# Adjacency-masked attention of normalised rows over 4096 keys with residual output

A Trainium2 kernel in raw Bass, and a series of changes to it. Each change is traced through the code, then its result is given.

The kernel walks 256 steps, one score tile of 128 rows by 512 keys per step, in 16 passes of two row blocks each. The first passes are unrolled, the middle ones run in a `Fori` loop, and the last pass and the trailing steps are unrolled again. While one block is scored, the next blocks are prepared by `pb` and `pc`: rows are loaded into `xq`, normalised, split into fp16 halves in `row`, transposed into `ho`, projected, and transposed again into `qT`. In the early steps the vector engine also builds key combinations in the PSUM tile `XF`, and the sync engine stores them to `kt`; from pass 2 on they serve Strassen-style products for two key groups. Sync, Pool, tensor, scalar and vector each run their own stream, and only counted semaphores order them.

## The inputs

The reference program's inputs, by name, type and shape:

~~~text
x: float32 [4096, 512]
adj: float32 [4096, 4096]
L0_gnn_key: float32 [4096, 512]
L0_gnn_value: float32 [4096, 512]
L0_gnn_Wq: float32 [512, 512]
L0_gnn_bq: float32 [512]
L0_gnn_Wk: float32 [512, 512]
L0_gnn_bk: float32 [512]
L0_gnn_Wv: float32 [512, 512]
L0_gnn_bv: float32 [512]
L0_gnn_Wm: float32 [512, 512]
L0_gnn_bm: float32 [512]
~~~

## The kernel

This version passes the check below. Parts that the changes do not touch are left out, as marked.

~~~python
import concourse.bass as bass
from concourse import mybir
from contextlib import ExitStack
def adjacency_attention(nc, x, adj, key, value, Wq, bq, Wk, bk, Wv, bv, Wm, bm, out):
    fp32 = mybir.dt.float32
    fp16 = mybir.dt.float16
    bf16 = mybir.dt.bfloat16
    i32 = mybir.dt.int32
    ALU = mybir.AluOpType
    ACT = mybir.ActivationFunctionType
    X = mybir.AxisListType.X
    ABSMAX = bass.bass_isa.ReduceOp.absmax
    P = 128
    N, D = x.shape
    M = key.shape[0]
    ND = D // P
    CW = 512
    CM = CW // P
    NC = M // CW
    NB = N // P
    STEPS = NB * NC
    PASS = 2 * NC
    NPASS = STEPS // PASS
    LAG_P = 9
    LAG_V = 11
    NPAIR = NC // 2
    ADJ_SLOTS = 2
    EPS = 1e-5
    ROOT = float(N) ** 0.5
    TOP = 8192.0
    TOPQ = TOP / 2
    PSCALE = 16384.0
    EXPONENT = 0x7F800000
    assert ROOT == 64.0 and NC == 8 and N % (2 * P) == 0 and M % CW == 0 and D == 4 * P
    ctx = ExitStack()
    with ctx:
        def sb(name, shape, dt=fp32):
            return ctx.enter_context(nc.sbuf_tensor(name, shape, dt))
        def sem(name):
            return ctx.enter_context(nc.semaphore(name))
# ... lines 41 to 57 left out
        EARLY = {"bqc": ND, "bkc": ND, "bvc": ND, "ksum": NC, "vsum": NC + 2, "wmax": 5, "wpart": 2 * ND, "bdot": ND + 1}
        SMALL = {"ast": 7, "vb": 8, "bn": 6, "mv": 2, "rstd": 3, "qst": 6, "qfirst": 6, "rsum": 3}
# ... lines 60 to 63 left out
        def small_of(name, table, kept):
            at = sum(list(table.values())[:list(table).index(name)]) + (P if kept is early else 0)
            return kept[:, at:at + table[name]]
# ... lines 67 to 70 left out
        FACTORS = ["B11", "B21", "B22", "T1", "T2", "T3", "T4"]
        kt = nc.dram_tensor("key_factors", [len(FACTORS), P, 4 * CW], fp16, kind="Internal")
# ... lines 73 to 81 left out
        def bank(name):
            return ctx.enter_context(nc.psum_tensor(name, [P, 512], fp32))
        S = [bank("S0"), bank("S1")]
        R = ctx.enter_context(nc.psum_tensor("R", [P, 4, 512], fp32))
        W, O, M0 = [R[:, 0, :], bank("W1")], [R[:, 1, :], R[:, 2, :]], R[:, 3, :]
        M1 = bank("M1")
        z0, z1 = Zbuf[:, 0, :], Zbuf[:, 1, :]
        def weight(z, at):
            return z[:, at:at + ND * D].rearrange("p (k d) -> p k d", k=ND)
        Wq_sb, Wk_sb = weight(z0, 0), weight(z0, ND * D)
# ... lines 92 to 99 left out
        FIRST_KEYS, ADJ_TURN = 2, 5
        FILLS = ["A"] * ND
# ... lines 102 to 104 left out
        RING = [W[0], O[0], O[1], M0]
        ROUND = {0: [W[0], O[0], O[1], S[0]], 1: [W[0], O[0], O[1], S[0]], 2: [W[0], O[0], O[1], S[1]]}
        B_BANKS = [M1, W[0], O[1], M0]
        def bank_of(n):
            if FILLS[n] == "B":
                return B_BANKS[n - FILLS.index("B")]
            return ROUND.get(n // ND, RING)[n % ND]
        def pair_of_banks(n):
            h = 1 if FILLS[n] == "B" else n % ND // 2
            return R[:, 2 * h:2 * h + 2, :].rearrange("p b n -> p (b n)")
        def last_in_bank(n):
            return max((k for k in range(n) if bank_of(k) is bank_of(n)), default=None)
        def read_by_act(n):
            return FILLS[n] == "Wm^T"
        def reads(n, by_act):
            return sum(read_by_act(k) == by_act for k in range(n + 1))
        def last_fill(what):
            return max(n for n, f in enumerate(FILLS) if f == what)
        V_SQUARES = [0, 0, 0, 1, 2, 3, 4, 6, 10]
        V_TILES = [0] * 10 + [4 * n for n in range(1, 9)]
# ... lines 125 to 130 left out
        HS = 512.0
        def k_stage(g):
            return Kbuf[:, g * 2048:(g + 1) * 2048].rearrange("p (j d) -> p j d", j=CM)
        def k_pair(g, half, s, n=1):
            at = (g * 2 + half) * ND * CW + s * CW
            return Kbuf[:, :].bitcast(fp16)[:, at:at + n * CW]
        V_PARTS = [(g * CM, CM) for g in range(NC - 1)] + [(M // P - 4, 2), (M // P - 2, 1), (M // P - 1, 1)]
        WM_STEP, SUM_STEP, BIAS_STEP, B_STEPS, B_OUT = 6, 7, 10, {7: 0, 8: 1, 9: 2, 10: 3}, (10, 11)
        VB_LARGEST, VB_SCALES = 8, 9
        V_LOADS = [(2,), (3,), (4, 5), (6, 7, 8, 9)]
        def v_stage(j, n=1):
            if j >= M // P - 2:
                return (xr, osb)[j - (M // P - 2)][:, :]
            return Vbuf[:, (j + 2) * D:(j + 2 + n) * D]
        def v_pair(j, half):
            at = (2 * j + half) * D
            return Vbuf[:, :].bitcast(fp16)[:, at:at + D]
        FIRST_ORDER, SECOND_ORDER = [0, 1, 2, 3, 4, 5, 7, 6], [6, 7, 0, 1, 2, 3, 4, 5]
        ONE, TWO = 7, 6
        def group_at(i, j):
            if isinstance(i, int) and i + j // PASS <= 0:
                return j % NC
            return (FIRST_ORDER if j % PASS < NC else SECOND_ORDER)[j % NC]
        def tile_of(i, j):
            g = group_at(i, j)
            return Zbuf[:, j // NC % 2, g * CW:(g + 1) * CW]
        def ring(q, h, s):
            at = (NC - 2) * 2 * ND * CW + (q * 4 + h * 2 + s) * CW
            return Kbuf[:, :].bitcast(fp16)[:, at:at + CW]
        def ring_slot(q):
            at = (NC - 2) * 2 * ND * CW + q * 4 * CW
            return Kbuf[:, :].bitcast(fp16)[:, at:at + 4 * CW]
        SUM_U, SUM_W = Zbuf[:, 1, ONE * CW:(ONE + 1) * CW], Zbuf[:, 1, TWO * CW:(TWO + 1) * CW]
        FULL_1, FULL_2 = Zbuf[:, 1, TWO * CW:(TWO + 1) * CW], Zbuf[:, 1, ONE * CW:(ONE + 1) * CW]
        mixes = Zbuf[:, 0, (NC - 2) * CW:NC * CW]
        qS = Zbuf[:, 1, 0:2 * CW].bitcast(fp16).rearrange("p (h s n) -> p h s n", h=2, s=2 * ND)
        UNIT, MAKE_STEP = NC - 2, 19
        XF = W[0]
        CHAIN = {"T1": 3, "T2": 2, "T4": 2, "T3": 3}
        PIECES = [(t, s) for s in range(2) for t in CHAIN]
        def chain_before(m):
            return sum(CHAIN[t] for t, _ in PIECES[:m])
        def top_bank(what):
            return {"A": W[1], "VB": O[0]}.get(what, M1)
        def blk(ap, s):
            return ap[:, s * P:(s + 1) * P]
# ... lines 177 to 252 left out
        Q_SMALL = 5
        TOPS = {"A": 1, "K0": 2, "K1": 3, "K2": 4, "K3": 5, "VB": 6}
        KPAIRS = {"K0": (0, 1), "K1": (1, 2), "K2": (2, 3), "K3": (3, 4)}
        def wait(eng, s, v):
            if not (isinstance(v, int) and v <= 0):
                eng.wait_ge(s, v)
        class Step:
            def __init__(self, i, j):
# ... lines 261 to 266 left out
                self.has_max = t >= 1 and (not late or t - 1 < STEPS)
                self.has_P = t >= LAG_P and (not late or t - LAG_P < STEPS)
                self.has_V = t >= LAG_V and (not late or t - LAG_V < STEPS)
                self.i = i
                if fixed and self.t < NC:
                    self.pb, self.pc = 1, self.t - 1
                elif fixed and self.t < 14:
                    self.pb, self.pc = 2, self.t - NC
                elif fixed and self.t < 21:
                    self.pb, self.pc = 3, self.t - 14
                elif self.c >= 5:
                    self.pb, self.pc = self.b + 2, self.c - 5
                else:
                    self.pb, self.pc = self.b + 1, self.c + 3
                self.n = self.pb + 1
                self.has_prep = not late or self.pb < NB
# ... lines 283 to 291 left out
                self.splits_q = self.pc == 4
                self.g = group_at(i, j)
                self.in_slot = NC * (j // NC) + self.g if fixed and i == 1 else j
                self.strassen = self.has_scores and (not fixed or i >= 2)
                self.unit = j - UNIT if self.strassen and UNIT <= j < UNIT + 4 else None
                self.unit_before = 3 * (i - 2)
                self.making = self.t - MAKE_STEP if fixed and MAKE_STEP - 1 <= self.t < MAKE_STEP + 2 * len(PIECES) else None
                self.adj_n = (PASS // ADJ_SLOTS) * i + j // ADJ_SLOTS
        def by_pool(j):
            return j % 4 == 3 and j > 3
        def in_pairs(eng, j):
            n = sum(by_pool(k) == by_pool(j) for k in range(j + 1))
            eng.wait_ge(v_ready2 if by_pool(j) else v_ready, n)
        LAST = LAG_V + 5
        SECOND_ROW = 9
        def second(s):
            u = s.j - LAG_P
            return u % 2 == 1 and not (isinstance(s.t, int) and s.t - LAG_P < SECOND_ROW)
        def spare(u):
            return isinstance(u, int) and u >= STEPS - NC and u // 2 % 2 == 0
        def spares(u):
            return sum(spare(k) for k in range(u % 2, u, 2)) if isinstance(u, int) else 0
        def slot_of(u, turn):
            if spare(u):
                return adjb[:, turn, :].bitcast(fp16).rearrange("p (h m n) -> p h m n", h=2, m=CM)
            return pT[:, turn, :, :, :]
        def landed(eng, u, turn, before):
            if spare(u):
                wait(eng, pT_spare[turn], 16 * (spares(u) + before))
            else:
                wait(eng, pT_in[turn], 16 * (u // 2 - spares(u) + before))
        def last_out(s):
            return isinstance(s.t, int) and s.b - 2 == NB - 1
        def rows_p(s):
            if spare(s.t - LAG_P):
                return qT[:, (s.j - LAG_P) % 2, :, :, :].rearrange("p h s n -> p h (s n)")
            return osb[:, :].bitcast(fp16).rearrange("p (h n) -> p h n", h=2) if second(s) else ph[:, :, :]
        FIRST = 3
        def run(engine, step):
            for i in range(FIRST):
                for j in range(PASS):
                    step(Step(i, j))
            with engine.Fori(FIRST, NPASS - 1) as i:
                for j in range(PASS):
                    step(Step(i, j))
            for j in range(PASS):
                step(Step(NPASS - 1, j))
            for j in range(LAST):
                step(Step(NPASS, j))
        block = ctx.enter_context(nc.Block())
        @block.sync
        def _(sp):
            def load_adj(b, c, slot):
                sp.dma_start(adjb[:, slot, :], adj[bass.ds(b * P, P), c * CW:(c + 1) * CW])\
                    .then_inc(adj_in[slot], 16)
# ... lines 347 to 353 left out
            for g in range(NC):
                if g == ADJ_TURN:
                    for t in range(ADJ_SLOTS):
                        load_adj(0, t, t)
                sp.dma_start(k_stage(g), kv[g, :, :, :]).then_inc(k_in[g], 16)
            def load_factor(what, q):
                sp.dma_start(ring_slot(q), kt[FACTORS.index(what), :, :]).then_inc(kr_in[q], 16)
            def h_T(s):
                wait(sp, h_split, s.n - 1)
                sp.sem_inc(split_seen, 1)
                wait(sp, outp_done, s.n - 4)
                sp.sem_inc(slot_seen, 1)
                sp.dma_start_transpose(ho[:, :, :, :].rearrange("p h s n -> p (h s) n"), row[:, :, :].rearrange("p h d -> p (h d)"))\
                    .then_inc(h_in, 16)
            def load_values(parts):
                for g in parts:
                    j, m = V_PARTS[g]
                    sp.dma_start(v_stage(j, m).rearrange("p (j d) -> p j d", j=m), vv[:, j:j + m, :]).then_inc(v_in[g], 16)
            sp.dma_start(Wm_sb, Wm.rearrange("(k p) d -> p k d", p=P)).then_inc(m_in, 16)
            sp.dma_start(Wv_sb, Wv.rearrange("(p k) d -> p k d", k=ND)).then_inc(wv_in, 16)
            load_values([0, 1])
            sp.wait_ge(dot_done, 1)
            sp.dma_start(xq[:, :], x[P:2 * P, :]).then_inc(x_in, 16)
            sp.dma_start(obias[:, :], bm.partition_broadcast(P)).then_inc(bm_in, 16)
            def step(s):
                rows = row[:, :, :].rearrange("p h d -> p (h d)")
                if s.pc == 2 and s.has_prep and not (isinstance(s.t, int) and s.t < PASS):
                    h_T(s)
                if s.unit == 0:
                    wait(sp, unit_mm, s.unit_before + 1)
                    load_factor("B22", 0)
                    sp.wait_ge(kt_stored, 16 * 2 * len(PIECES))
                    wait(sp, unit_mm, s.unit_before + 2)
                    load_factor("T3", 1)
                if s.unit == 1:
                    wait(sp, scores_done, s.t)
                    load_factor("T4", 2)
                if s.has_scores and s.more_adj:
                    wait(sp, z1_ready, s.t + 1)
                    sp.sem_inc(slot_seen, 1)
                    load_adj(s.b + (s.c + ADJ_SLOTS) // NC, group_at(s.i, s.j + ADJ_SLOTS), s.j % ADJ_SLOTS)
                if s.pc == 2 and s.has_prep and isinstance(s.t, int) and s.t < PASS:
                    h_T(s)
                if s.has_P:
                    u = s.j - LAG_P
                    wait(sp, p_lo, s.t - LAG_P + 1)
                    sp.sem_inc(split_seen, 1)
                    turn = s.t - LAG_P
                    if not isinstance(s.t, int) or turn < STEPS - NC:
# ... lines 403 to 409 left out
                if s.c == 4 and s.has_out and not last_out(s):
                    wait(sp, o_split, s.b - 1)
                    sp.sem_inc(split_seen, 1)
                    if s.has_next:
                        wait(sp, qp_done, s.b + 2)
                        sp.sem_inc(slot_seen, 1)
                    sp.dma_start_transpose(ho[:, :, :, :].rearrange("p h s n -> p (h s) n"), rows).then_inc(o_in, 16)
                if s.splits_q and s.has_prep:
                    wait(sp, q_split, s.n - 1)
                    sp.sem_inc(split_seen, 1)
                    wait(sp, scores_done, NC * (s.n - 2))
                    sp.sem_inc(slot_seen, 1)
                    sp.dma_start_transpose(qT[:, 1 - s.p, :, :, :].rearrange("p h s n -> p (h s) n"), rows).then_inc(q_in, 16)
                    if s.more_x:
                        sp.dma_start(xq[:, :], x[bass.ds((s.pb + 1) * P, P), :]).then_inc(x_in, 16)
                first_out = isinstance(s.t, int) and s.b == 2
                if s.c == first_out and s.has_out:
                    o = s.b - 2
                    if first_out:
                        in_pairs(sp, M // P - 2)
                    wait(sp, stored, 16 * o)
                    sp.dma_start(xr[:, :], x[bass.ds(o * P, P), :]).then_inc(x2_in, 16)
                if isinstance(s.t, int) and s.t < len(V_LOADS):
                    load_values(V_LOADS[s.t])
                if s.making is not None:
                    if s.making in (1, 3, 5):
                        factor, g, at = (("B11", ONE, 0), ("B21", ONE, 2), ("B22", TWO, 2))[s.making // 2]
                        src = Kbuf[:, :].bitcast(fp16)[:, g * 2 * ND * CW:(g + 1) * 2 * ND * CW]\
                            .rearrange("p (h n) -> p h n", h=2)[:, :, at * CW:(at + 2) * CW]
                        sp.dma_start(kt[FACTORS.index(factor), :, :].rearrange("p (h n) -> p h n", h=2), src).then_inc(kb_stored, 16)
                    if s.making >= 0:
                        (t, part), half = PIECES[s.making // 2], s.making % 2
                        dst = kt[FACTORS.index(t), :, :].rearrange("p (h s n) -> p h s n", h=2, s=2)
                        sp.wait_ge(kt_lo, s.making + 1)
                        sp.dma_start(dst[:, :, part, half * 256:(half + 1) * 256], tb[:, :, :]).then_inc(kt_stored, 16)
                if s.strassen and s.j < 4:
                    if s.j == 0:
                        sp.wait_ge(kb_stored, 16 * 3)
                        sp.wait_ge(x_step, chain_before(7))
                        wait(sp, scores_done, PASS * (s.i - 1) + UNIT + 4)
                    if s.j == 1:
                        sp.wait_ge(kt_stored, 16 * 10)
                    if s.j == 2:
                        sp.wait_ge(x_step, chain_before(8))
                    if s.j == 3:
                        sp.wait_ge(kt_stored, 16 * 12)
                    load_factor(("B21", "T1", "B11", "T2")[s.j], (2, 3, 0, 1)[s.j])
                if s.c == 7 and s.has_out:
                    o = s.b - 2
                    if last_out(s):
                        for h in range(2):
                            sp.wait_ge(res_ready, o + 1 + h)
                            sp.dma_start(out[o * P:(o + 1) * P, h * 256:(h + 1) * 256], xr[:, h * 256:(h + 1) * 256]).then_inc(stored, 16)
# ... lines 463 to 468 left out
        def _(pool):
# ... lines 470 to 474 left out
            def identity(nth):
                pool.memset(ident[:, :], 0.0).then_inc(ident_ready, 1)
                pool.wait_ge(ident_ready, 2 * nth - 1)
                pool.affine_select(out=ident[:, :], in_=ident[:, :], compare_op=ALU.not_equal, fill=1.0,
                                   base=0, pattern=[[-1, P]], channel_multiplier=1).then_inc(ident_ready, 1)
            identity(1)
            def rstd_of(n):
                wait(pool, stats_ready, n)
                nc.gpsimd.tensor_tensor(rstd[:, 0:1], mv[:, 1:2], eps[:, :], ALU.add).then_inc(var_ready, 1)
                wait(pool, var_ready, n)
                nc.gpsimd.tensor_tensor(rstd[:, 1:2], rstd[:, 0:1], mhalf[:, :], ALU.pow).then_inc(root_ready, 1)
                wait(pool, root_ready, n)
                nc.gpsimd.tensor_tensor(rstd[:, 2:3], rstd[:, 1:2], hscale[:, :], ALU.mult).then_inc(rstd_ready, 1)
# ... lines 488 to 510 left out
            def root_of(what):
                pool.wait_ge(wide_done, TOPS[what])
                nc.gpsimd.tensor_tensor(gmax[0:1, 5:6], gmax[0:1, 2:3] if what == "VB" else gmax[0:1, 6:7], half[0:1, :], ALU.pow)\
                    .then_inc(top_ready, 1)
# ... lines 515 to 532 left out
            def row_mixes(i):
                wait(pool, q_in, 16 * (2 * i + 1))
                wait(pool, p_lo, PASS * (i - 1) + NC + 2)
                for p, full in enumerate((FULL_1, FULL_2)):
                    hi, lo = [qT[:, p, h, :, :].rearrange("p s n -> p (s n)") for h in range(2)]
# ... lines 538 to 542 left out
                nc.gpsimd.tensor_tensor(s3, a11, a21, ALU.subtract)
                wait(pool, s_steps, 4 * (i - 2) + 3)
                nc.gpsimd.tensor_tensor(s2, s1, a11, ALU.subtract).then_inc(s_steps, 1)
                wait(pool, s_steps, 4 * (i - 2) + 4)
                nc.gpsimd.tensor_tensor(s4, a12, s2, ALU.subtract).then_inc(s_made, 1)
            def step(s):
                if s.pc == 0 and s.has_prep and isinstance(s.t, int) and s.t < NC:
                    rstd_of(s.n)
                if isinstance(s.t, int):
                    if s.t == 0:
                        root_of("K2")
                    if s.t == 1:
                        first_row_units(2)
                    if s.t == 2:
                        root_of("K3")
                    if s.t == 3:
                        first_row_units(3)
                    if s.t == VB_LARGEST:
                        root_of("VB")
                if isinstance(s.t, int) and s.t == SUM_STEP:
                    pool.wait_ge(wm_seen, 1)
                    pool.wait_ge(start_act, ND)
                    pool.wait_ge(w_sum, 1)
                    for k in range(ND):
                        weighted_sum(sum_o, term_o, WmT[:, k, :], k, bvc, o_sum)
                if isinstance(s.t, int) and s.t == VB_SCALES:
                    pool.wait_ge(v_small, 4)
                    for j in filter(by_pool, range(M // P)):
                        nc.gpsimd.tensor_scalar(v_stage(j), v_stage(j), v_scale, None, ALU.mult).then_inc(v_scaled, 1)
                for half in range(2):
                    for j in v_tiles(s, half):
                        if by_pool(j):
                            pool.wait_ge(v_hi, j + 1)
                            nc.gpsimd.tensor_tensor(v_pair(j, 1), v_stage(j), v_pair(j, 0), ALU.subtract)\
                                .then_inc(v_ready2, 1)
                if s.pc == 0 and s.has_prep and not (isinstance(s.t, int) and s.t < NC):
                    rstd_of(s.n)
                if isinstance(s.t, int) and s.t == STEPS - PASS:
                    pool.wait_ge(kt_stored, 16 * 2 * len(PIECES))
                    identity(2)
                if s.c == 2 and s.has_out:
                    wait(pool, x2_in, 16 * (s.b - 1))
                    if isinstance(s.t, int) and s.b == 2:
                        pool.wait_ge(bias_read, 1)
                    nc.gpsimd.tensor_tensor(xr[:, :], xr[:, :], obias[:, :], ALU.add).then_inc(xr_ready, 1)
                if s.strassen and s.j == 3:
                    row_mixes(s.i)
            run(pool, step)
        @block.tensor
        def _(pe):
            def split_product(ps, lhs, rhs, start, stop, added=False):
                nc.tensor.matmul(ps, lhs[0], rhs[0], start=start, stop=False, skip_group_check=added)
                nc.tensor.matmul(ps, lhs[0], rhs[1], start=False, stop=False, skip_group_check=added)
                return nc.tensor.matmul(ps, lhs[1], rhs[0], start=False, stop=stop, skip_group_check=added)
            def transpose_x(n):
                wait(pe, xs_ready, n)
                wait(pe, q_ready, n - 1)
                for s in range(ND):
                    last = nc.tensor.transpose(blk(M0, s), blk(xq, s), ident[:, :])
                last.then_inc(xT_done, 1)
            def project_q(n, out_before):
                if isinstance(n, int) and n == 1:
                    pe.wait_ge(hT_ready, 1)
                else:
                    wait(pe, h_in, 16 * (n - 1))
                wait(pe, res_ready, out_before)
                for s in range(ND):
# ... lines 610 to 612 left out
            def transpose_q():
                pe.wait_ge(q_scaled, 1)
                for s in range(ND):
                    last = nc.tensor.transpose(blk(M0, s), blk(qrow, s), ident[:, :])
                last.then_inc(qTp_done, 1)
            def flat_max(what, part, cols):
                pe.wait_ge(part_max, TOPS[what])
                if what == "VB":
                    pe.wait_ge(start_dve, reads(last_fill(NC - 1), False))
                M1 = top_bank(what)
                for c in range(cols):
# ... lines 624 to 643 left out
            def filled(last):
                nonlocal fill
                last.then_inc(start_mm, 1)
                fill += 1
# ... lines 648 to 653 left out
            def product_b(k):
                if k == 0:
                    pe.wait_ge(start_act, ND)
                    pe.wait_ge(wv_in, 16)
                    pe.wait_ge(start_dve, reads(last_fill(NC - 1), False))
                for s in range(ND):
                    last = nc.tensor.matmul(bank_of(fill + s)[:, :], Wv_sb[:, k, s * P:(s + 1) * P], WmT[:, k, :],
# ... lines 661 to 665 left out
            def skip_fill():
                nonlocal fill
                fill += 1
            def transpose_wm():
                pe.wait_ge(m_in, 16)
                wmv = Wm_sb.rearrange("f s (e k) -> f s k e", k=ND)
                for k in range(ND):
# ... lines 673 to 675 left out
                    filled(last)
            def sum_over_partitions(ps, part):
                return nc.tensor.matmul(ps, ones.to_broadcast([P, P]), part, start=True, stop=True)
            def out_bias():
# ... lines 680 to 690 left out
            def unread(n):
                for _ in range(n):
                    nc.tensor.matmul(S[1][:, 0:P], ident[:, :], ident[:, :], start=True, stop=True)
# ... lines 694 to 727 left out
            transpose_q()
            spread_max("K1")
            transpose_key(1)
            pe.wait_ge(w_sum, 1)
            pe.wait_ge(aside_read, 2)
            sum_over_partitions(wrow[:, :], sum_w).then_inc(aside_mm, 1)
            def unit_product(ps, lhs, q, start):
                for f in range(2):
                    last = split_product(ps[:, :], [lhs[:, h, f, :] for h in range(2)], [ring(q, h, f) for h in range(2)],
                                         start and f == 0, f == 1, added=not start)
                return last
            def step(s):
                if s.has_scores:
                    if s.c == 0:
                        if isinstance(s.t, int) and s.t == 0:
                            pe.wait_ge(q_ready, 1)
                        wait(pe, q_in, 16 * s.b)
                    if isinstance(s.t, int) and s.t < NC:
                        pe.wait_ge(start_dve, reads(last_fill(s.t), False))
                    if s.unit is None:
                        wait(pe, z1_ready, s.t - 1)
# ... lines 749 to 752 left out
                    elif s.unit == 0:
                        wait(pe, z1_ready, s.t - 1)
                        wait(pe, kr_in[0], 32 * (s.i - 2) + 16)
                        unit_product(S[s.j % 2], qT[:, 0, :, 0:2, :], 0, True).then_inc(unit_mm, 1)
                        wait(pe, kr_in[1], 32 * (s.i - 2) + 16)
                        wait(pe, s_ready, s.i - 1)
                        unit_product(W[0], qS[:, :, 2:4, :], 1, True).then_inc(unit_mm, 1)
                        wait(pe, kr_in[2], 32 * (s.i - 2) + 16)
                        wait(pe, p1_ready, s.i - 1)
                        unit_product(S[s.j % 2], qT[:, 0, :, 2:4, :], 2, False).then_inc(scores_done, 1)
                    elif s.unit == 1:
                        wait(pe, z1_ready, s.t - 1)
                        wait(pe, kr_in[3], 16 * (s.i - 1))
                        unit_product(S[s.j % 2], qS[:, :, 0:2, :], 3, True).then_inc(unit_mm, 1)
                    elif s.unit == 2:
                        wait(pe, kr_in[1], 32 * (s.i - 1))
                        unit_product(W[0], qS[:, :, 4:6, :], 1, True).then_inc(scores_done, 1)
                    else:
                        wait(pe, z1_ready, s.t)
                        wait(pe, kr_in[2], 32 * (s.i - 1))
                        unit_product(W[0], qT[:, 1, :, 2:4, :], 2, False).then_inc(scores_done, 1)
                if isinstance(s.t, int):
                    if s.t == 0:
# ... lines 776 to 794 left out
                if s.has_V:
# ... lines 796 to 800 left out
                    if jw % NC == 0:
                        wait(pe, o_split, s.b - 2)
                        if isinstance(s.t, int) and s.t < LAG_V + PASS:
                            pe.wait_ge(bias_read, 1)
                            if s.t > LAG_V:
                                pe.wait_ge(start_dve, reads(len(FILLS) - 1, False))
                    if isinstance(s.t, int) and s.t < LAG_V + NC:
                        for m in range(CM):
                            in_pairs(pe, (s.t - LAG_V) * CM + m)
                    for m in range(CM):
                        if s.unit == 1 and m == CM - 1:
                            wait(pe, mixed, 2 * (s.i - 1))
                            wait(pe, kr_in[0], 32 * (s.i - 1))
                            unit_product(S[s.j % 2], qS[:, :, 6:8, :], 0, False).then_inc(scores_done, 1)
                        tile = group_at(s.i, jw) * CM + m
                        last = split_product(O[(jw // NC) % 2][:, :], [slot_of(s.t - LAG_V, jw % 2)[:, h, m, :] for h in range(2)],
# ... lines 817 to 819 left out
                if s.pc == 3 and s.has_prep:
                    if isinstance(s.t, int) and s.t < NC:
                        pe.wait_ge(k_small, 4 * NPAIR)
                    elif isinstance(s.t, int) and s.t < PASS:
                        pe.wait_ge(start_dve, reads(FILLS.index("B"), False))
                    project_q(s.n, s.n - 4)
                if s.c == 3 and s.has_out and last_out(s):
# ... lines 827 to 832 left out
                if s.c == 6 and s.has_out and last_out(s):
                    for h, ps in enumerate((M1, O[1 - s.p])):
                        pe.wait_ge(res_ready, s.b - 2)
                        for f in range(ND):
                            if h == 0 and f % 2 == 0:
                                pe.wait_ge(last_lo, f // 2 + 1)
                            last = split_product(ps[:, 0:256], [ho[:, k, f, :] for k in range(2)],
                                                 [B_sb[:, k, f, h * 256:(h + 1) * 256] for k in range(2)], f == 0, f == ND - 1)
                        last.then_inc(outp_done, 1)
                if s.c == 6 and s.has_out and not last_out(s):
                    wait(pe, o_in, 16 * (s.b - 1))
# ... lines 844 to 846 left out
                    for f in range(ND):
                        last = split_product(M1[:, :], [ho[:, h, f, :] for h in range(2)],
                                             [B_sb[:, h, f, :] for h in range(2)], f == 0, f == ND - 1)
                    last.then_inc(outp_done, 1)
            run(pe, step)
        @block.scalar
        def _(act):
            for n, b in enumerate((bq, bk, bv)):
                act.dma_start(bias_rows[n:n + 1, :], b.rearrange("(a d) -> a d", a=1)).then_inc(b_in, 16)
            def h_T(n, out_before):
                wait(act, xT_done, n)
                wait(act, outp_done, out_before)
                nc.scalar.activation(ho[:, 0, :, :].rearrange("p s n -> p (s n)"), M0[:, :], ACT.Copy).then_inc(h_hi, 1)
            def q_high(n, p):
                wait(act, qTp_done, n)
                nc.scalar.activation(qT[:, p, 0, :, :].rearrange("p s n -> p (s n)"), M0[:, :], ACT.Copy).then_inc(q_hi, 1)
# ... lines 863 to 868 left out
            def high_of_pair(dst, scale):
                nonlocal fill
                nc.scalar.activation(dst, pair_of_banks(fill), ACT.Copy, scale=scale).then_inc(start_hi, 2)
                fill += 2
# ... lines 873 to 904 left out
            def high_b_of(k):
                nonlocal fill
                nc.scalar.activation(B_sb[:, 0, k, :], bank_of(fill)[:, :], ACT.Copy, scale=b_scale).then_inc(start_hi, 1)
                fill += 1
# ... lines 909 to 944 left out
            def step(s):
# ... lines 946 to 1012 left out
                if s.splits_q and s.has_prep:
                    wait(act, q_scaled, s.n)
                    wait(act, h_in, 16 * (s.n - 1))
                    nc.scalar.activation(row[:, 0, :], xq[:, :], ACT.Copy).then_inc(q_hi, 1)
                if isinstance(s.t, int):
                    if s.t in (0, 1):
# ... lines 1019 to 1024 left out
        def _(dve):
            def row_stats(n):
                wait(dve, x_in, 16 * n)
                nc.vector.bn_stats(bn[:, :], xq[:, :]).then_inc(bn_ready, 1)
            def mean_var():
                nc.vector.bn_aggr(mv[:, :], bn[:, :]).then_inc(stats_ready, 1)
            def normalise(n):
                wait(dve, stats_ready, n)
                nc.vector.tensor_scalar(xq[:, :], xq[:, :], mv[:, 0:1], 0.0, ALU.subtract, ALU.max).then_inc(xn_ready, 1)
            def row_dot(n, qst=qst):
                nc.vector.tensor_tensor_reduce(out=xq[:, :], in0=xq[:, :], in1=wrow[:, :], scale=1.0, scalar=0.0, op0=ALU.mult,
                                               op1=ALU.add, accum_out=qst[:, 4:5]).then_inc(dot_done, 1)
# ... lines 1037 to 1056 left out
            def row_mix(n, scale, qst=qst):
                wait(dve, dot_done, n)
                nc.vector.tensor_scalar(qst[:, 5:6], qst[:, 4:5], scale, qk, ALU.mult, ALU.add).then_inc(mix_ready, 1)
# ... lines 1060 to 1074 left out
            def q_low(n, p):
                wait(dve, q_hi, n)
                nc.vector.tensor_tensor(qT[:, p, 1, :, :].rearrange("p s n -> p (s n)"), M0[:, :],
                                        qT[:, p, 0, :, :].rearrange("p s n -> p (s n)"), ALU.subtract).then_inc(q_ready, 1)
# ... lines 1079 to 1110 left out
            def largest_keys(what, a, b):
                nc.vector.tensor_reduce(kst[:, 6, a:b], ksum[:, 2 * a:2 * b].rearrange("p (a b) -> p a b", b=2), X, ALU.max)\
                    .then_inc(part_max, 1)
# ... lines 1114 to 1134 left out
            def low_of_pair(high, low, scale):
# ... lines 1136 to 1139 left out
                fill += 2
            def largest(at, weights):
                for n, w in enumerate(weights):
                    last = nc.vector.tensor_reduce(wmax[:, at + n:at + n + 1], w.rearrange("p k d -> p (k d)"), X,
                                                   ALU.max, apply_absolute_value=True)
                return last
            def widest_product(what, cols):
                widest(what, cols).then_inc(wide_done, 1)
                dve.wait_ge(wide_done, TOPS[what])
                nc.vector.tensor_tensor(gmax[0:1, 4:5], gmax[0:1, 0:1], gmax[0:1, 1:2], ALU.mult).then_inc(top_ready, 1)
# ... lines 1150 to 1203 left out
            def skip_wm():
                nonlocal fill
                fill += ND
            def add_bias():
                dve.wait_ge(bm_in, 16)
                dve.wait_ge(bias_mm, 1)
                nc.vector.tensor_tensor(obias[:, :], O[0][:, :], obias[:, :], ALU.add).then_inc(bias_read, 1)
# ... lines 1211 to 1215 left out
            def make_factor(m):
                t, f = PIECES[m]
                b11, b12, b21, b22 = [[k_pair(g, h, f + at) for h in range(2)] for at in (0, 2) for g in (ONE, TWO)]
                terms = {"T1": [(b12[0], b11[0], ALU.subtract), (None, b12[1], ALU.add), (None, b11[1], ALU.subtract)],
                         "T2": [(b22[0], None, ALU.subtract), (None, b22[1], ALU.add)],
                         "T4": [(b21[0], None, ALU.subtract), (None, b21[1], ALU.add)],
                         "T3": [(b22[0], b12[0], ALU.subtract), (None, b22[1], ALU.add), (None, b12[1], ALU.subtract)]}
                wait(dve, kt_lo, 2 * m)
                for k, (first, second, op) in enumerate(terms[t]):
                    wait(dve, x_step, chain_before(m) + k)
                    nc.vector.tensor_tensor(XF[:, :], XF[:, :] if first is None else first,
                                            XF[:, :] if second is None else second, op).then_inc(x_step, 1)
            def tile_max(s):
                if s.has_max:
                    if not s.has_scores:
                        wait(dve, drop_ready, s.t)
                    q, c = (s.j - 1) // NC % 2, group_at(s.i, s.j - 1)
                    last = tile_of(s.i, s.j - 1)
                    nc.vector.tensor_tensor_reduce(out=last, in0=drop[:, :], in1=last, scale=1.0, scalar=-3.4e38,
                                                   op0=ALU.add, op1=ALU.max, accum_out=cmx[:, q, c:c + 1])\
                        .then_inc(cmax_ready, 1)
                    if s.c == 0:
                        wait(dve, cmax_ready, s.t)
                        nc.vector.tensor_reduce(smx[:, q, 0:NPAIR], cmx[:, q, :].rearrange("p (a b) -> p a b", b=2), X, ALU.max)\
                            .then_inc(rowmax_ready, 1)
                        wait(dve, exp_done, NPAIR * (s.b - 2))
                        nc.vector.tensor_copy(smx[:, q, NPAIR:2 * NPAIR], unit[:, q, :]).then_inc(smax_ready, 1)
                        wait(dve, rowmax_ready, 3 * s.b - 2)
                        nc.vector.tensor_tensor(smx[:, q, 0:NPAIR], smx[:, q, 0:NPAIR], unit[:, q, :], ALU.mult).then_inc(rowmax_ready, 1)
                        wait(dve, rowmax_ready, 3 * s.b - 1)
                        nc.vector.tensor_reduce(smx[:, q, 2 * NPAIR:2 * NPAIR + 1], smx[:, q, 0:NPAIR], X, ALU.max).then_inc(rowmax_ready, 1)
                        wait(dve, rowmax_ready, 3 * s.b)
                        nc.vector.tensor_scalar(smx[:, q, 2 * NPAIR + 1:2 * NPAIR + 2], smx[:, q, 2 * NPAIR:2 * NPAIR + 1], -1.0, None,
                                                ALU.mult).then_inc(smax_ready, 1)
            def step(s):
# ... lines 1251 to 1262 left out
                if s.has_scores:
# ... lines 1264 to 1273 left out
                    wait(dve, adj_in[s.j % ADJ_SLOTS], 16 * (s.adj_n + 1))
                    wait(dve, p_lo, s.t - PASS - s.j + s.in_slot + 1)
                    wait(dve, drop_ready, s.t)
                    shift = rs[:, r, 3, s.g // 2:s.g // 2 + 1]
# ... lines 1278 to 1281 left out
                    else:
                        bank, other = ((S[s.j % 2], SUM_U), (W[0], SUM_W), (W[0], SUM_U))[s.unit - 1]
                        wait(dve, mixed, 2 * (s.i - 1))
                        nc.vector.scalar_tensor_tensor(out=z, in0=bank[:, :], scalar=shift, in1=other,
                                                       op0=ALU.add, op1=ALU.add).then_inc(y_ready, 1)
                        wait(dve, y_ready, s.unit_before + s.unit)
                        nc.vector.tensor_tensor(z, z, adjb[:, s.j % ADJ_SLOTS, :], ALU.mult).then_inc(z1_ready, 1)
                if s.unit != 1:
                    tile_max(s)
                if isinstance(s.t, int):
# ... lines 1292 to 1297 left out
                    if s.t == VB_LARGEST:
                        dve.wait_ge(v_sum, len(V_PARTS))
                        nc.vector.tensor_reduce(wmax[:, 4:5], vsum[:, :], X, ALU.max).then_inc(part_max, 1)
                if s.pc == 0 and s.has_prep:
# ... lines 1302 to 1311 left out
                if s.making is not None and s.making >= 0:
                    dve.wait_ge(kt_hi, s.making + 1)
                    half = s.making % 2
                    nc.vector.tensor_tensor(tb[:, 1, :], XF[:, half * 256:(half + 1) * 256], tb[:, 0, :], ALU.subtract).then_inc(kt_lo, 1)
                if isinstance(s.t, int) and s.t < NC - FIRST_KEYS:
                    key_low(s.t + FIRST_KEYS)
# ... lines 1318 to 1351 left out
                    if s.t == VB_LARGEST:
                        widest_product("VB", 3)
                if s.pc == 0 and s.has_prep:
                    mean_var()
                if s.pc == 1 and s.has_prep:
                    normalise(s.n)
                if s.making is not None and s.making % 2 == 1 and s.making < 2 * len(PIECES) - 2:
                    make_factor((s.making + 1) // 2)
                if s.c == 3 and s.has_out:
                    o, q = s.b - 2, s.p
                    wait(dve, exp_done, NPAIR * (o + 1))
                    nc.vector.tensor_reduce(rsum[:, 0:1], psums[:, q, :], X, ALU.add).then_inc(rsum_ready, 1)
                    wait(dve, rsum_ready, 3 * o + 1)
# ... lines 1365 to 1382 left out
                if s.pc == 1 and s.has_prep:
                    wait(dve, h_hi, s.n)
                    wait(dve, rstd_ready, s.n)
                    nc.vector.scalar_tensor_tensor(out=row[:, 1, :], in0=xq[:, :], scalar=rstd[:, 2:3], in1=row[:, 0, :],
                                                   op0=ALU.mult, op1=ALU.subtract).then_inc(h_split, 1)
                if s.pc == 2 and s.has_prep:
                    wait(dve, h_split, s.n - 1)
                    row_dot(s.n)
                if s.pc == 3 and s.has_prep:
# ... lines 1392 to 1394 left out
                if s.splits_q and s.has_prep:
                    wait(dve, q_hi, s.n)
                    nc.vector.tensor_tensor(row[:, 1, :], xq[:, :], row[:, 0, :], ALU.subtract).then_inc(q_split, 1)
                if s.c == 6 and s.has_out:
                    wait(dve, outp_done, s.b - 1)
                    wait(dve, xr_ready, s.b - 1)
                    if isinstance(s.t, int):
                        dve.wait_ge(ounit_ready, 1)
                    if last_out(s):
                        for h, ps in enumerate((M1, O[1 - s.p])):
                            dve.wait_ge(outp_done, NB + h)
                            cols = slice(h * 256, (h + 1) * 256)
                            nc.vector.scalar_tensor_tensor(out=xr[:, cols], in0=ps[:, 0:256], scalar=ounit[:, :], in1=xr[:, cols],
# ... lines 1408 to 1412 left out
_INS = ["x", "adj", "L0_gnn_key", "L0_gnn_value", "L0_gnn_Wq", "L0_gnn_bq", "L0_gnn_Wk", "L0_gnn_bk",
        "L0_gnn_Wv", "L0_gnn_bv", "L0_gnn_Wm", "L0_gnn_bm"]
_OUTS = [((4096, 512), "float32")]
def kernel(**inputs):
# ... lines 1417 to 1422 left out
    for name in _INS:
        a = _np.ascontiguousarray(inputs[name])
        arrays[f"in_{name}_dram"] = a
        args.append(nc.dram_tensor(f"in_{name}_dram", a.shape, _mybir.dt.from_np(a.dtype), kind="ExternalInput").ap())
    for i, (shape, dtype) in enumerate(_OUTS):
        dt = _mybir.dt.from_np(_np.dtype(dtype))
        args.append(nc.dram_tensor(f"out_{i}_dram", shape, dt, kind="ExternalOutput").ap())
# ... lines 1430 to 1433 left out
~~~

## The check

Each version is built for the chip and then run in the instruction-level simulator with its race detector on. The run must end, and the outputs must be finite and agree with the reference within bounds. A version can fail by a data race (a PSUM bank conflict among them), a semaphore race, a deadlock, NaN or inf, wrong values, a read of memory that it has not written, or a refusal by the build. The simulator fills memory that was never written with NaN and refuses most reads of bytes that still belong to an earlier tile.

## Change 1, to the kernel above

~~~diff
--- before.py
+++ after.py
@@ -270,10 +270,8 @@
                 self.i = i
                 if fixed and self.t < NC:
                     self.pb, self.pc = 1, self.t - 1
-                elif fixed and self.t < 14:
+                elif fixed and self.t < NC + 5:
                     self.pb, self.pc = 2, self.t - NC
-                elif fixed and self.t < 21:
-                    self.pb, self.pc = 3, self.t - 14
                 elif self.c >= 5:
                     self.pb, self.pc = self.b + 2, self.c - 5
                 else:
~~~

The change ends the second row block's special preparation schedule at step 12 and drops the third's, so from step 13 on `Step` takes `pb` and `pc` from the general rule. Two things are to be checked: whether `row_stats` at step 13 finds `xq` loaded and no engine waits in a circle, and whether `h_T` and the `qT` transpose, one step earlier, still find `ho`, `row` and `qT` free.

At step 13 `c` is 5 and `b` is 1, so the general rule gives `pb` 3, `pc` 0 and `n` 4. `row_stats(4)` waits for `x_in` 64. A `splits_q` step with `more_x` set loads block `pb + 1`, so sync step 12 queues block 3 and raises `x_in` from 48 to 64. That load stands behind `z1_ready` 13, `p_lo` 4, `q_split` 2 and `scores_done` 8, all counts of steps up to 12. `q_split` 2 also ends the last reads of `xq`. Pool's `rstd_of(4)` follows `mean_var` of step 13, and its result is needed at step 14. None of these waits is for the work of a later step.

`h_T` now runs at step 15 behind `h_split` 3, posted at step 14. Block 2's transpose into `ho` had landed: ACT waited for `h_in` 32 and `q_scaled` 3 before its copy into `row`, `q_split` followed, and `h_split` comes later in the vector FIFO. Block 3's halves enter `row` at step 14, after `row_stats(4)` has seen `x_in` 64. Sync queued that load behind block 2's `qT` transpose, and the Trainium skill's DMA page says that a semaphore increment lands only after every earlier write from its engine, so that transpose has read `row`. ACT overwrites `row` again at step 17 only after `h_in` 48. The `qT` transpose at step 17 fills slot 1 behind `scores_done` 16, when block 1's scores are finished; PE asks for `q_in` 48 at step 24.

Verdict: it passes the check.

Result: the version passed the check.

## Change 2, to the kernel above

This one passes the check and is taken as given; a later change starts from it.

~~~diff
--- before.py
+++ after.py
@@ -164,7 +164,7 @@
         FULL_1, FULL_2 = Zbuf[:, 1, TWO * CW:(TWO + 1) * CW], Zbuf[:, 1, ONE * CW:(ONE + 1) * CW]
         mixes = Zbuf[:, 0, (NC - 2) * CW:NC * CW]
         qS = Zbuf[:, 1, 0:2 * CW].bitcast(fp16).rearrange("p (h s n) -> p h s n", h=2, s=2 * ND)
-        UNIT, MAKE_STEP = NC - 2, 19
+        UNIT = NC - 2
         XF = W[0]
         CHAIN = {"T1": 3, "T2": 2, "T4": 2, "T3": 3}
         PIECES = [(t, s) for s in range(2) for t in CHAIN]
@@ -295,7 +295,7 @@
                 self.strassen = self.has_scores and (not fixed or i >= 2)
                 self.unit = j - UNIT if self.strassen and UNIT <= j < UNIT + 4 else None
                 self.unit_before = 3 * (i - 2)
-                self.making = self.t - MAKE_STEP if fixed and MAKE_STEP - 1 <= self.t < MAKE_STEP + 2 * len(PIECES) else None
+                self.making = j if fixed and i == 1 else j - PASS if fixed and i == 0 else None
                 self.adj_n = (PASS // ADJ_SLOTS) * i + j // ADJ_SLOTS
         def by_pool(j):
             return j % 4 == 3 and j > 3
@@ -326,7 +326,7 @@
             if spare(s.t - LAG_P):
                 return qT[:, (s.j - LAG_P) % 2, :, :, :].rearrange("p h s n -> p h (s n)")
             return osb[:, :].bitcast(fp16).rearrange("p (h n) -> p h n", h=2) if second(s) else ph[:, :, :]
-        FIRST = 3
+        FIRST = 2
         def run(engine, step):
             for i in range(FIRST):
                 for j in range(PASS):
@@ -358,13 +358,6 @@
                 sp.dma_start(k_stage(g), kv[g, :, :, :]).then_inc(k_in[g], 16)
             def load_factor(what, q):
                 sp.dma_start(ring_slot(q), kt[FACTORS.index(what), :, :]).then_inc(kr_in[q], 16)
-            def h_T(s):
-                wait(sp, h_split, s.n - 1)
-                sp.sem_inc(split_seen, 1)
-                wait(sp, outp_done, s.n - 4)
-                sp.sem_inc(slot_seen, 1)
-                sp.dma_start_transpose(ho[:, :, :, :].rearrange("p h s n -> p (h s) n"), row[:, :, :].rearrange("p h d -> p (h d)"))\
-                    .then_inc(h_in, 16)
             def load_values(parts):
                 for g in parts:
                     j, m = V_PARTS[g]
@@ -376,13 +369,9 @@
             sp.dma_start(xq[:, :], x[P:2 * P, :]).then_inc(x_in, 16)
             sp.dma_start(obias[:, :], bm.partition_broadcast(P)).then_inc(bm_in, 16)
             def step(s):
-                rows = row[:, :, :].rearrange("p h d -> p (h d)")
-                if s.pc == 2 and s.has_prep and not (isinstance(s.t, int) and s.t < PASS):
-                    h_T(s)
                 if s.unit == 0:
                     wait(sp, unit_mm, s.unit_before + 1)
                     load_factor("B22", 0)
-                    sp.wait_ge(kt_stored, 16 * 2 * len(PIECES))
                     wait(sp, unit_mm, s.unit_before + 2)
                     load_factor("T3", 1)
                 if s.unit == 1:
@@ -392,8 +381,13 @@
                     wait(sp, z1_ready, s.t + 1)
                     sp.sem_inc(slot_seen, 1)
                     load_adj(s.b + (s.c + ADJ_SLOTS) // NC, group_at(s.i, s.j + ADJ_SLOTS), s.j % ADJ_SLOTS)
-                if s.pc == 2 and s.has_prep and isinstance(s.t, int) and s.t < PASS:
-                    h_T(s)
+                rows = row[:, :, :].rearrange("p h d -> p (h d)")
+                if s.pc == 2 and s.has_prep:
+                    wait(sp, h_split, s.n - 1)
+                    sp.sem_inc(split_seen, 1)
+                    wait(sp, outp_done, s.n - 4)
+                    sp.sem_inc(slot_seen, 1)
+                    sp.dma_start_transpose(ho[:, :, :, :].rearrange("p h s n -> p (h s) n"), rows).then_inc(h_in, 16)
                 if s.has_P:
                     u = s.j - LAG_P
                     wait(sp, p_lo, s.t - LAG_P + 1)
@@ -432,8 +426,8 @@
                 if isinstance(s.t, int) and s.t < len(V_LOADS):
                     load_values(V_LOADS[s.t])
                 if s.making is not None:
-                    if s.making in (1, 3, 5):
-                        factor, g, at = (("B11", ONE, 0), ("B21", ONE, 2), ("B22", TWO, 2))[s.making // 2]
+                    if 0 <= s.making < 3:
+                        factor, g, at = (("B11", ONE, 0), ("B21", ONE, 2), ("B22", TWO, 2))[s.making]
                         src = Kbuf[:, :].bitcast(fp16)[:, g * 2 * ND * CW:(g + 1) * 2 * ND * CW]\
                             .rearrange("p (h n) -> p h n", h=2)[:, :, at * CW:(at + 2) * CW]
                         sp.dma_start(kt[FACTORS.index(factor), :, :].rearrange("p (h n) -> p h n", h=2), src).then_inc(kb_stored, 16)
@@ -445,15 +439,9 @@
                 if s.strassen and s.j < 4:
                     if s.j == 0:
                         sp.wait_ge(kb_stored, 16 * 3)
-                        sp.wait_ge(x_step, chain_before(7))
+                        sp.wait_ge(kt_stored, 16 * 2 * len(PIECES))
                         wait(sp, scores_done, PASS * (s.i - 1) + UNIT + 4)
-                    if s.j == 1:
-                        sp.wait_ge(kt_stored, 16 * 10)
-                    if s.j == 2:
-                        sp.wait_ge(x_step, chain_before(8))
-                    if s.j == 3:
-                        sp.wait_ge(kt_stored, 16 * 12)
-                    load_factor(("B21", "T1", "B11", "T2")[s.j], (2, 3, 0, 1)[s.j])
+                    load_factor(("B11", "T2", "B21", "T1")[s.j], s.j)
                 if s.c == 7 and s.has_out:
                     o = s.b - 2
                     if last_out(s):
@@ -546,7 +534,7 @@
                 wait(pool, s_steps, 4 * (i - 2) + 4)
                 nc.gpsimd.tensor_tensor(s4, a12, s2, ALU.subtract).then_inc(s_made, 1)
             def step(s):
-                if s.pc == 0 and s.has_prep and isinstance(s.t, int) and s.t < NC:
+                if s.pc == 0 and s.has_prep:
                     rstd_of(s.n)
                 if isinstance(s.t, int):
                     if s.t == 0:
@@ -575,8 +563,6 @@
                             pool.wait_ge(v_hi, j + 1)
                             nc.gpsimd.tensor_tensor(v_pair(j, 1), v_stage(j), v_pair(j, 0), ALU.subtract)\
                                 .then_inc(v_ready2, 1)
-                if s.pc == 0 and s.has_prep and not (isinstance(s.t, int) and s.t < NC):
-                    rstd_of(s.n)
                 if isinstance(s.t, int) and s.t == STEPS - PASS:
                     pool.wait_ge(kt_stored, 16 * 2 * len(PIECES))
                     identity(2)
@@ -1355,7 +1341,7 @@
                     mean_var()
                 if s.pc == 1 and s.has_prep:
                     normalise(s.n)
-                if s.making is not None and s.making % 2 == 1 and s.making < 2 * len(PIECES) - 2:
+                if s.making is not None and s.making % 2 == 1 and -1 <= s.making < 2 * len(PIECES) - 2:
                     make_factor((s.making + 1) // 2)
                 if s.c == 3 and s.has_out:
                     o, q = s.b - 2, s.p
~~~

## Change 3, to the kernel above

~~~diff
--- before.py
+++ after.py
@@ -382,7 +382,6 @@
                 if s.unit == 0:
                     wait(sp, unit_mm, s.unit_before + 1)
                     load_factor("B22", 0)
-                    sp.wait_ge(kt_stored, 16 * 2 * len(PIECES))
                     wait(sp, unit_mm, s.unit_before + 2)
                     load_factor("T3", 1)
                 if s.unit == 1:
@@ -392,8 +391,13 @@
                     wait(sp, z1_ready, s.t + 1)
                     sp.sem_inc(slot_seen, 1)
                     load_adj(s.b + (s.c + ADJ_SLOTS) // NC, group_at(s.i, s.j + ADJ_SLOTS), s.j % ADJ_SLOTS)
-                if s.pc == 2 and s.has_prep and isinstance(s.t, int) and s.t < PASS:
-                    h_T(s)
+                rows = row[:, :, :].rearrange("p h d -> p (h d)")
+                if s.pc == 2 and s.has_prep:
+                    wait(sp, h_split, s.n - 1)
+                    sp.sem_inc(split_seen, 1)
+                    wait(sp, outp_done, s.n - 4)
+                    sp.sem_inc(slot_seen, 1)
+                    sp.dma_start_transpose(ho[:, :, :, :].rearrange("p h s n -> p (h s) n"), rows).then_inc(h_in, 16)
                 if s.has_P:
                     u = s.j - LAG_P
                     wait(sp, p_lo, s.t - LAG_P + 1)
~~~

The change removes the `kt_stored` wait before the `T3` load and puts an inline transpose of `row` into `ho` where the second guarded `h_T` call stood. Two things are to be checked: whether each block's `row` is transposed into `ho` exactly once, matching the `h_in` counts, given the `h_T` call at the top of `step`, and whether every `T3` piece has landed in `kt` before `load_factor` reads it.

The call at the top of `step` is still there, guarded by `s.pc == 2` and not `s.t < PASS`; the inline transpose has only `s.pc == 2 and s.has_prep`. Blocks 1 and 2 reach `pc` 2 at steps 3 and 10, below 16, so each is transposed once and `h_in` goes to 16 and 32. Block 3 reaches `pc` 2 at step 16 with `n` 4. There `h_T` issues a transpose that takes `h_in` to 48, and the inline code issues a second one into the same `ho`. Its `h_split` 3 is already met and `outp_done` 0 is no wait, so nothing demands `h_in` 48 between the two writes. The Trainium skill's DMA page says that one queue does not order two DMAs.

The second place loses its own wait as well. `T3` ends with stores 15 and 16, and sync's remaining wait on `kt_stored` reaches only `16 * 12`. That load comes at step 38, so whether or not another wait covers those stores, the two writes of `ho` at step 16 race first.

Verdict: it fails with a data race.

Result: the version failed with a data race.

~~~text
RaceCondition: Single-core race (core 0)
WRITE(ho) without proper synchronization with prior op WRITE(ho) that updates h_in to 48, but this WRITE only waited on h_in >= 32. Both are SDMA packets (numbered per (queue, engine) ring, over the whole run, in the order their producers registered them): prior is packets on HWDGE queue of SP (qSPDynamicHW) engines 0,1,2,3,4,5,6,7,8,9,10,11,12,13,14,15 (#62 on engine 0); current is packets on HWDGE queue of SP (qSPDynamicHW) engines 0,1,2,3,4,5,6,7,8,9,10,11,12,13,14,15 (#64 on engine 0): the two DMAs spray these bytes over their engines differently (or the simulator does not know which engin [cut]
[cut]
~~~

## Change 4, on top of change 2

~~~diff
--- before.py
+++ after.py
@@ -270,10 +270,8 @@
                 self.i = i
                 if fixed and self.t < NC:
                     self.pb, self.pc = 1, self.t - 1
-                elif fixed and self.t < 14:
+                elif fixed and self.t < NC + 5:
                     self.pb, self.pc = 2, self.t - NC
-                elif fixed and self.t < 21:
-                    self.pb, self.pc = 3, self.t - 14
                 elif self.c >= 5:
                     self.pb, self.pc = self.b + 2, self.c - 5
                 else:
@@ -576,10 +574,10 @@
             run(pool, step)
         @block.tensor
         def _(pe):
-            def split_product(ps, lhs, rhs, start, stop, added=False):
-                nc.tensor.matmul(ps, lhs[0], rhs[0], start=start, stop=False, skip_group_check=added)
-                nc.tensor.matmul(ps, lhs[0], rhs[1], start=False, stop=False, skip_group_check=added)
-                return nc.tensor.matmul(ps, lhs[1], rhs[0], start=False, stop=stop, skip_group_check=added)
+            def split_product(ps, lhs, rhs, start, stop):
+                nc.tensor.matmul(ps, lhs[0], rhs[0], start=start, stop=False)
+                nc.tensor.matmul(ps, lhs[0], rhs[1], start=False, stop=False)
+                return nc.tensor.matmul(ps, lhs[1], rhs[0], start=False, stop=stop)
             def transpose_x(n):
                 wait(pe, xs_ready, n)
                 wait(pe, q_ready, n - 1)
@@ -717,10 +715,10 @@
             pe.wait_ge(w_sum, 1)
             pe.wait_ge(aside_read, 2)
             sum_over_partitions(wrow[:, :], sum_w).then_inc(aside_mm, 1)
-            def unit_product(ps, lhs, q, start):
+            def unit_product(ps, lhs, q, fresh):
                 for f in range(2):
                     last = split_product(ps[:, :], [lhs[:, h, f, :] for h in range(2)], [ring(q, h, f) for h in range(2)],
-                                         start and f == 0, f == 1, added=not start)
+                                         fresh and f == 0, f == 1)
                 return last
             def step(s):
                 if s.has_scores:
@@ -1206,7 +1204,6 @@
                          "T2": [(b22[0], None, ALU.subtract), (None, b22[1], ALU.add)],
                          "T4": [(b21[0], None, ALU.subtract), (None, b21[1], ALU.add)],
                          "T3": [(b22[0], b12[0], ALU.subtract), (None, b22[1], ALU.add), (None, b12[1], ALU.subtract)]}
-                wait(dve, kt_lo, 2 * m)
                 for k, (first, second, op) in enumerate(terms[t]):
                     wait(dve, x_step, chain_before(m) + k)
                     nc.vector.tensor_tensor(XF[:, :], XF[:, :] if first is None else first,
~~~

The change applies the general preparation schedule from step 13, drops `skip_group_check` from `split_product`, renames a parameter, and removes the `kt_lo` wait in `make_factor`. Two things are to be checked: whether `unit_product` with `fresh` false may add to a bank whose group was already stopped, and whether every read of `XF` for the previous piece is ordered before `make_factor` overwrites it.

`fresh` takes the role of `start`, so every start and stop value is what it was; only `skip_group_check` goes. The first adding product is the third one of unit 0, at step 38. The Trainium skill's PSUM page says that `last_mm` has no effect and that a matmul without `first_mm` adds where the written bit is set, so on the chip that sum stands.

At step 17 `making` is 1. The vector engine waits for `kt_hi` 2, reads columns 256 to 511 of `XF` into `tb[:, 1, :]`, and posts `kt_lo` 2. Since `s.making % 2 == 1`, the same step calls `make_factor(1)`, the `T2` piece. Its first operation, `b22[0]` minus `XF`, writes all 512 columns of `XF`. The only wait left is `x_step` at `chain_before(1)`, which is 3 and was posted by `T1`'s three operations at step 15, before that read was issued.

No semaphore therefore places the read ahead of the overwrite. The kernel places a wait even between successive vector operations on `XF`, and the check does not take their order in one engine's stream as a substitute: this is a data race on `XF`.

Verdict: it fails with a data race.

Result: the version failed with a data race.

~~~text
RaceCondition: Single-core race (core 0)
WRITE(R) without proper synchronization with prior op READ(R) which is DVE instruction #280, but this WRITE is only synchronized with DVE instructions through #278.
Prior Instruction I-5035 : DVE TensorTensor wait:S[kt_hi]>=2 out=[dt.float16@early_set+256:[[512, 128], [1, 256]]] in=[dt.float32@R_set+256:[[2048, 128], [1, 256]], dt.float16@early_set:[[512, 128], [1, 256]]] op=AluOpType.subtract  update:S[kt_lo]++1
Current Instruction I-5039 : DVE TensorTensor wait:S[x_step]>=3 out=[dt.float32@R_set:[[2048, 128], [1, 512]]] in=[dt.float16@Kbuf_set+25600:[[32768, 128], [1, 512]], dt.float32@R_set:[[2048, 128], [1, 512]]] op=AluOpType.subtract  update:S[x_step]++1
~~~
